# A change to a kernel

A Trainium2 kernel in raw Bass. Each change is traced through the code before it is run; then its result is given, and at the end why.

## The inputs

From the reference program:

~~~python
kernel_name = 'mk_seq_postln_d1_jaxref_r4_90f13b'
_drawn_inputs = setup_inputs
def setup_inputs(seed: int=0):
    np.random.seed(seed)
    _w = jnp.asarray
    def _L0_attn_setup():
        import jax, jax.numpy as jnp
        import numpy as np
        B, L, D = (8, 1024, 256)
        K = 32
        key = jax.random.key(seed)
        kx, kw, kb = jax.random.split(key, 3)
        x = jax.random.normal(kx, (B, L, D), dtype=jnp.float32)
        W = jax.random.normal(kw, (K, D), dtype=jnp.float32) * 0.02
        b = jax.random.normal(kb, (K,), dtype=jnp.float32) * 0.02
        return {'x': x, 'W': W, 'b': b}
    _L0_attn_in = _L0_attn_setup()
    def _L0_ffn_setup():
        import jax, jax.numpy as jnp
        import numpy as np
        E, K = (8, 2)
        DM, DE = (256, 704)
        B, S = (1, 512)
        EPS = 1e-06
        def _rmsnorm(x, w):
            var = jnp.mean(jnp.square(x), axis=-1, keepdims=True)
            return x * jax.lax.rsqrt(var + EPS) * w
        key = jax.random.key(seed)
        kx, kg, k1, k2, k3 = jax.random.split(key, 5)
        def kaiming_uniform(k, shape, fan_in):
            bound = 1.0 / np.sqrt(fan_in)
            return jax.random.uniform(k, shape, jnp.float32, -bound, bound)
        return {'x': jax.random.normal(kx, (B, S, DM), jnp.float32), 'gate_w': kaiming_uniform(kg, (E, DM), DM), 'rms_w': jnp.ones((DM,), jnp.float32), 'W1': kaiming_uniform(k1, (E, DE, DM), DE * DM), 'W2': kaiming_uniform(k2, (E, DE, DM), DE * DM), 'W3': kaiming_uniform(k3, (E, DM, DE), DM * DE)}
    _L0_ffn_in = _L0_ffn_setup()
    _d = {'L0_attn_x': _L0_attn_in['x'], 'L0_attn_W': _L0_attn_in['W'], 'L0_attn_b': _L0_attn_in['b'], 'L0_ffn_gate_w': _L0_ffn_in['gate_w'], 'L0_ffn_rms_w': _L0_ffn_in['rms_w'], 'L0_ffn_W1': _L0_ffn_in['W1'], 'L0_ffn_W2': _L0_ffn_in['W2'], 'L0_ffn_W3': _L0_ffn_in['W3']}
    _x0 = _d['L0_attn_x']
    _d['L0_attn_x'] = jax.random.normal(jax.random.fold_in(jax.random.key(seed), 1), (4, 1024, 256), dtype=_x0.dtype)
    del _x0
    return _d
def setup_inputs(seed=0):
    import zlib
    import numpy as np
    out = dict(_drawn_inputs(seed))
    spreads = {'L0_ffn_rms_w': (1.0, 0.6)}
    factors = {'L0_attn_b': 8.0,
     'L0_ffn_gate_w': 64.0,
     'L0_ffn_W1': 64.0,
     'L0_ffn_W2': 64.0,
     'L0_ffn_W3': 64.0}
    for name, (base, spread) in spreads.items():
        noise = np.random.default_rng([zlib.crc32(name.encode()), seed]).standard_normal(out[name].shape)
        drawn = base * np.exp(spread * noise) if base else spread * noise
        out[name] = jnp.asarray(drawn.astype(out[name].dtype))
    for name, factor in factors.items():
        out[name] = (out[name] * factor).astype(out[name].dtype)
    return out
~~~

## The kernel

This version passes the check below.

~~~python
import concourse.bass as bass
from concourse import mybir
from contextlib import ExitStack
F32 = mybir.dt.float32
BF16 = mybir.dt.bfloat16
I32 = mybir.dt.int32
U32 = mybir.dt.uint32
ALU = mybir.AluOpType
ACT = mybir.ActivationFunctionType
AXX = mybir.AxisListType.X
P = 128
class Chain:
    def __init__(self, eng, sem):
        self.eng, self.sem, self.n, self.shift = eng, sem, 0, None
    def link(self, ins):
        ins.then_inc(self.sem, 1)
        self.n += 1
        self.eng.wait_ge(self.sem, self.n if self.shift is None else self.shift + self.n)
    def enter(self, i, per):
        self.start, self.per, self.shift = self.n, per, i * per
    def leave(self, rounds):
        assert self.n == self.start + self.per, (self.n - self.start, self.per)
        self.n, self.shift = self.start + self.per * rounds, None
def build(nc, x, x_t, band_w_t, band_b, gate_w_t, rms_w, w12, w3_main, w3_tail, out):
    B, L, D = x.shape
    KB = band_b.shape[1]
    E = gate_w_t.shape[1]
    TAIL = w3_tail.shape[1]
    N = B * L
    NT = N // P
    TB = L // P
    KC = D // P
    DE = w12.shape[2] // (2 * KC)
    TOPK = 2
    NC = TOPK * NT
    ST = NC + E - 1
    PAIRS = (ST - 3) // 2
    HALF = DE // 2
    FC = (DE + P - 1) // P
    FOFF = [f * P for f in range(FC - 1)] + [DE - P]
    BW = 160
    EW = 2 * KC * DE
    EW3 = FC * D
    LN_EPS, RMS_EPS = 1e-5, 1e-6
    RB = 8
    assert ST % 2 == 1 and E == 8 and B % 2 == 0 and TB % 4 == 0 and BW >= P + KB and TAIL == DE - (FC - 1) * P
    band_d = nc.dram_tensor("band_d", [NT, P * (BW + 1)], F32).ap()
    y_d = nc.dram_tensor("y_d", [N, D], F32).ap()
    moe_d = nc.dram_tensor("moe_d", [TOPK * N + P, D], F32).ap()
    x_rows = x.rearrange("b (j p) d -> b p j d", p=P)
    out_rows = out.rearrange("b (j p) d -> b p j d", p=P)
    moe_pairs = moe_d[0:TOPK * N, :].rearrange("(k t p) d -> t p k d", k=TOPK, p=P)
    with ExitStack() as ctx:
        def sb(name, shape, dt=F32):
            return ctx.enter_context(nc.sbuf_tensor(name, shape, dt))
        def sem(name):
            return ctx.enter_context(nc.semaphore(name))
        bank = [ctx.enter_context(nc.psum_tensor(f"bank{i}", [P, 512], F32)) for i in range(4)]
        up_ps = ctx.enter_context(nc.psum_tensor("up_ps", [P, 2, 512], F32))
        gate_ps = ctx.enter_context(nc.psum_tensor("gate_ps", [P, 2, 512], F32))
        w12_sb = sb("w12_sb", [P, E * EW])
        w3_sb = sb("w3_sb", [P, E * EW3])
        xt_sb = [w12_sb[:, (E - 2) * EW + p * KC * L:(E - 2) * EW + (p + 1) * KC * L]
                 .rearrange("p (c l) -> p c l", c=KC) for p in range(2)]
        assert 2 * KC * L <= 2 * EW
        tok = sb("tok", [P, B * (TB + 1), D])
        ident = sb("ident", [P, P])
        tri = sb("tri", [P, P], BF16)
        ones = sb("ones", [P, P], BF16)
        zero_b = sb("zero_b", [P, 2 * ST], BF16)
        zeros = sb("zeros", [P, BW + 1])
        iota_p = sb("iota_p", [P, P], BF16)
        iota_s = sb("iota_s", [P, ST], BF16)
        iota_e = sb("iota_e", [P, E])
        row_1 = sb("row_1", [P, 1])
        combo = sb("combo", [P, NC])
        band_wt = sb("band_wt", [P, KC, KB])
        gate_wt = sb("gate_wt", [P, KC, E])
        bias_sb = sb("bias_sb", [P, KB])
        rms_sb = sb("rms_sb", [P, D])
        stats = sb("stats", [P, NT, 6])
        mean = sb("mean", [P, NT])
        rstd = sb("rstd", [P, NT])
        var = sb("var", [P, NT])
        root = sb("root", [P, NT])
        tmp = sb("tmp", [P, NT])
        shift = sb("shift", [P, NT])
        ssq = sb("ssq", [P, NT])
        soft_s = sb("soft_s", [P, TB])
        rl_sb = sb("rl_sb", [P, TB, E])
        top_v = sb("top_v", [P, TB, 8])
        top_i = sb("top_i", [P, TB, 8], U32)
        val = sb("val", [P, NT, TOPK])
        idx_f = sb("idx_f", [P, NT, TOPK])
        mix_w = sb("mix_w", [P, TOPK, NT])
        seg = [sb(f"seg{q}", [P, E]) for q in range(2)]
        seg_n = sb("seg_n", [P, E])
        seg_i = sb("seg_i", [P, E], I32)
        pos_f = sb("pos_f", [P, NC])
        pos_i = sb("pos_i", [P, NC], I32)
        part_i = sb("part_i", [P, NC], I32)
        lo_f = sb("lo_f", [P, NC])
        hi_f = sb("hi_f", [P, NC])
        list_f = sb("list_f", [P, ST])
        list_z = sb("list_z", [P, ST])
        dst_i = sb("dst_i", [P, ST], I32)
        src_i = sb("src_i", [P, ST], I32)
        owner = sb("owner", [P, ST], I32)
        gat_i = [sb(f"gat_i{q}", [P, 1], I32) for q in range(2)]
        sca_i = [sb(f"sca_i{q}", [P, 1], I32) for q in range(2)]
        arena = sb("arena", [P, 3900])
        def carve(at, sizes):
            views = []
            for n, dt, pattern, dims in sizes:
                words = n if dt in (F32, I32) else n // 2
                v = arena[:, at:at + words]
                v = v if dt == F32 else v.bitcast(dt)
                views.append(v.rearrange(pattern, **dims) if pattern else v)
                at += words
            assert at <= 3900, at
            return views
        a = carve(0, [(D, F32, None, {})] * 4 + [(D, F32, "p (c n) -> p c n", dict(c=KC))] * 2
                  + [(TB * KB, F32, "p (j k) -> p j k", dict(k=KB))] * 2
                  + [(2 * P, F32, None, {})] * 6)
        y_sb, yt_sb, prob, band_sb, band_t = a[0:4], a[4:6], a[6:8], a[8:12], a[12:14]
        a = carve(6 * D, [(NC * E, F32, "p (k t e) -> p k t e", dict(k=TOPK, e=E))]
                  + [(NT * E, F32, "p (t e) -> p t e", dict(e=E))] * 2
                  + [(NT * E, BF16, "p (t e) -> p t e", dict(e=E))]
                  + [(P, BF16, None, {})] * RB + [(2 * ST, BF16, "p (a j) -> p a j", dict(a=2))] * RB)
        chosen, scan, picked, oh_lo, oh_hi = a[0], a[1:3], a[3], a[4:4 + RB], a[4 + RB:]
        own_cmp = carve(6 * D, [(ST * E, F32, "p (j e) -> p j e", dict(e=E))])[0]
        a = carve(0, [(D, F32, None, {})] * 2 + [(D, F32, "p (c n) -> p c n", dict(c=KC))] * 2
                  + [(D, F32, None, {})] * 2 + [(DE, F32, None, {})] * 2
                  + [(FC * P, F32, "p (f n) -> p f n", dict(n=P))])
        yg, ygt, o_sb, silu_sb, hid, hid_t = a[0:2], a[2:4], a[4:6], a[6], a[7], a[8]
        pair = carve(0, [(TOPK * D, F32, "p (k d) -> p k d", dict(k=TOPK))] * 4)
        square = carve(14 * D, [(D, F32, None, {})])[0]
        zero_ready = sem("zero_ready")
        const_ready = sem("const_ready")
        consts_in = sem("consts_in")
        band_zeroed = sem("band_zeroed")
        x_in = sem("x_in")
        xt_in = [sem(f"xt_in{q}") for q in range(2)]
        logits_ready = sem("logits_ready")
        logits_used = sem("logits_used")
        shifted = sem("shifted")
        exp_done = sem("exp_done")
        prob_ready = sem("prob_ready")
        skewed = [sem(f"skewed{q}") for q in range(2)]
        band_in = [sem(f"band_in{q}") for q in range(4)]
        bandt_ready = sem("bandt_ready")
        bandt_done = sem("bandt_done")
        mixed = sem("mixed")
        mix_used = sem("mix_used")
        dve_chain = sem("dve_chain")
        dve_tick = sem("dve_tick")
        var_ready = sem("var_ready")
        root_ready = sem("root_ready")
        z_ready = sem("z_ready")
        sq_done = sem("sq_done")
        y_ready = sem("y_ready")
        y_out = [sem(f"y_out{q}") for q in range(4)]
        yt_ready = sem("yt_ready")
        yt_done = sem("yt_done")
        routed = sem("routed")
        router_used = sem("router_used")
        gap_ready = sem("gap_ready")
        gap_exp = sem("gap_exp")
        picked_ready = sem("picked_ready")
        ranks_ready = sem("ranks_ready")
        onehot_ready = sem("onehot_ready")
        onehot_used = sem("onehot_used")
        list_ready = sem("list_ready")
        lists_done = sem("lists_done")
        w3_zeroed = sem("w3_zeroed")
        weights_in = sem("weights_in")
        table_warm = sem("table_warm")
        gat_copied = sem("gat_copied")
        dst_copied = sem("dst_copied")
        pool_tick = sem("pool_tick")
        gathered = [sem(f"gathered{q}") for q in range(2)]
        ygt_ready = sem("ygt_ready")
        ygt_done = sem("ygt_done")
        hid_ps_ready = sem("hid_ps_ready")
        silu_done = sem("silu_done")
        hid_done = sem("hid_done")
        hidt_ready = sem("hidt_ready")
        hidt_done_a = sem("hidt_done_a")
        hidt_done_b = sem("hidt_done_b")
        o_ps_ready = sem("o_ps_ready")
        o_done = sem("o_done")
        scattered = sem("scattered")
        pair_in = [sem(f"pair_in{q}") for q in range(4)]
        pair_used = sem("pair_used")
        var2_ready = sem("var2_ready")
        root2_ready = sem("root2_ready")
        shift_ready = sem("shift_ready")
        normed = sem("normed")
        res_out = sem("res_out")
        block = ctx.enter_context(nc.Block())
        @block.sync
        def _(sp):
            for q in range(4):
                sp.sem_inc(y_out[q], 16)
            sp.dma_start(band_wt[:], band_w_t.rearrange("(c p) k -> p c k", p=P)).then_inc(consts_in, 16)
            sp.dma_start(bias_sb[:], band_b.to_broadcast([P, KB])).then_inc(consts_in, 16)
            sp.dma_start(gate_wt[:], gate_w_t.rearrange("(c p) e -> p c e", p=P)).then_inc(consts_in, 16)
            sp.dma_start(rms_sb[:], rms_w.to_broadcast([P, D])).then_inc(consts_in, 16)
            for b in range(B):
                if b >= 2:
                    sp.wait_ge(logits_ready, b - 1)
                sp.dma_start(xt_sb[b % 2], x_t[:, b * L:(b + 1) * L].rearrange("(c p) l -> p c l", p=P)) \
                    .then_inc(xt_in[b % 2], 16)
                sp.dma_start(tok[:, b * (TB + 1):b * (TB + 1) + TB, :], x_rows[b]).then_inc(x_in, 16)
            def weights(e):
                sp.dma_start(w12_sb[:, e * EW:(e + 1) * EW], w12[e]).then_inc(weights_in, 16)
                sp.dma_start(w3_sb[:, e * EW3:(e + 1) * EW3 - D], w3_main[e]).then_inc(weights_in, 16)
                sp.dma_start(w3_sb[P - TAIL:P, (e + 1) * EW3 - D:(e + 1) * EW3], w3_tail[e]).then_inc(weights_in, 16)
            sp.wait_ge(w3_zeroed, 1)
            for q in range(2):
                sp.wait_ge(skewed[q], 16 + 16 * (B // 2))
            for q in range(4):
                sp.dma_start(band_sb[q][:, 0:BW], band_d[q:q + 1, 0:P * BW].rearrange("a (p c) -> p (a c)", p=P)) \
                    .then_inc(band_in[q], 16)
            with sp.Fori(1, NT // 4) as i:
                for q in range(4):
                    sp.wait_ge(bandt_ready, i * 4 + (q - 3))
                    sp.dma_start(band_sb[q][:, 0:BW],
                                 band_d[bass.ds(i * 4 + q, 1), 0:P * BW].rearrange("a (p c) -> p (a c)", p=P)) \
                        .then_inc(band_in[q], 16)
            for e in range(E):
                weights(e)
            with sp.Fori(0, NT // 4) as i:
                for q in range(4):
                    sp.wait_ge(y_ready, i * 4 + (q + 1))
                    sp.dma_start(y_d[bass.ds((i * 4 + q) * P, P), :], y_sb[q]).then_inc(y_out[q], 16)
            sp.wait_ge(scattered, 16 * ST)
            with sp.Fori(0, B) as b:
                for j in range(TB):
                    sp.wait_ge(pair_used, b * TB + (j + 1))
                    sp.dma_start(pair[j % 4], moe_pairs[bass.ds(b * TB + j, 1)].rearrange("a p k d -> p (a k) d")) \
                        .then_inc(pair_in[j % 4], 16)
            with sp.Fori(0, B) as b:
                sp.wait_ge(normed, b * TB + TB)
                sp.dma_start(out_rows[bass.ds(b, 1)].rearrange("a p j d -> p (a j) d"),
                             tok[:, bass.ds(b * (TB + 1), TB), :]).then_inc(res_out, 16)
            sp.wait_ge(res_out, 16 * B)
        @block.gpsimd
        def _(pool):
            pool.memset(zeros[:], 0.0).then_inc(zero_ready, 1)
            for t in (ident, tri, zero_b):
                pool.memset(t[:], 0.0).then_inc(zero_ready, 1)
            for b in range(B):
                pool.memset(tok[:, b * (TB + 1) + TB, :], 0.0).then_inc(zero_ready, 1)
            for q in range(4):
                pool.memset(band_sb[q][:, BW:2 * P], 0.0).then_inc(zero_ready, 1)
            pool.memset(w3_sb[0:P - TAIL, :].rearrange("p (e f d) -> p e f d", e=E, f=FC)[:, :, FC - 1, :], 0.0) \
                .then_inc(w3_zeroed, 1)
            pool.memset(ones[:], 1.0).then_inc(const_ready, 1)
            for t, step, base, down in ((iota_p, 1, 0, 0), (iota_s, 1, 0, 0), (iota_e, 1, 0, 0),
                                        (row_1, 1, 1, 1), (combo, 1, 0, 0)):
                pool.iota(t[:], pattern=[[step, t.shape[1]]], base=base, channel_multiplier=down,
                          allow_small_or_imprecise_dtypes=True).then_inc(const_ready, 1)
            pool.wait_ge(zero_ready, 4 + B + 4)
            pool.affine_select(out=ident[:], in_=ident[:], compare_op=ALU.not_equal, fill=1.0, base=0,
                               pattern=[[-1, P]], channel_multiplier=1).then_inc(const_ready, 1)
            pool.affine_select(out=tri[:], in_=tri[:], compare_op=ALU.is_ge, fill=1.0, base=0,
                               pattern=[[-1, P]], channel_multiplier=1).then_inc(const_ready, 1)
            def gather(n, q, first=False):
                if not first:
                    pool.wait_ge(ygt_ready, n - 1)
                pool.tensor_copy(gat_i[q][:], src_i[:, bass.ds(n, 1)]).then_inc(gat_copied, 1)
                pool.wait_ge(gat_copied, n + 1)
                pool.sem_inc(pool_tick, 1)
                pool.indirect_dma_start(out=yg[q], out_offset=None, in_=y_d[:, :],
                                        in_offset=bass.IndirectOffsetOnAxis(ap=gat_i[q][:], axis=0)) \
                    .then_inc(gathered[q], 16)
            def scatter(n, q, first=False):
                if not first:
                    pool.wait_ge(scattered, n * 16)
                pool.tensor_copy(sca_i[q][:], dst_i[:, bass.ds(n, 1)]).then_inc(dst_copied, 1)
                pool.wait_ge(dst_copied, n + 1)
                pool.wait_ge(o_done, n + 1)
                pool.sem_inc(pool_tick, 1)
                pool.indirect_dma_start(out=moe_d[:, :],
                                        out_offset=bass.IndirectOffsetOnAxis(ap=sca_i[q][:], axis=0),
                                        in_=o_sb[q], in_offset=None).then_inc(scattered, 16)
            for q in range(4):
                pool.wait_ge(y_out[q], 16 + 16 * (NT // 4))
            pool.wait_ge(lists_done, 1)
            gather(0, 0, first=True)
            gather(1, 1, first=True)
            gather(2, 0)
            scatter(0, 0, first=True)
            gather(3, 1)
            scatter(1, 1)
            gather(4, 0)
            scatter(2, 0)
            with pool.Fori(1, PAIRS) as i:
                gather(i * 2 + 3, 1)
                scatter(i * 2 + 1, 1)
                gather(i * 2 + 4, 0)
                scatter(i * 2 + 2, 0)
            scatter(ST - 2, 1)
            scatter(ST - 1, 0)
        @block.scalar
        def _(act):
            act.wait_ge(zero_ready, 1)
            act.dma_start(band_d.rearrange("t (p c) -> p t c", p=P),
                          zeros[:].rearrange("p (a c) -> p a c", a=1).to_broadcast([P, NT, BW + 1])) \
                .then_inc(band_zeroed, 16)
            for q in range(2):
                act.sem_inc(skewed[q], 16)
            act.activation(root[:, 0:1], zeros[:, 0:1], ACT.Exp).then_inc(table_warm, 1)
            act.wait_ge(band_zeroed, 16)
            with act.Fori(0, B // 2) as i:
                for q in range(2):
                    b = i * 2 + q
                    act.wait_ge(shifted, b + 1)
                    act.activation(prob[q], prob[q], ACT.Exp).then_inc(exp_done, 1)
                    act.wait_ge(prob_ready, b + 1)
                    act.dma_start(band_d[bass.ds(b * TB, TB), :].rearrange("j (p c) -> p j c", p=P)[:, :, 0:KB],
                                  prob[q]).then_inc(skewed[q], 16)
            with act.Fori(0, NT // 2) as i:
                for q in range(2):
                    act.wait_ge(bandt_ready, i * 2 + (q + 1))
                    act.activation(band_t[q], bank[q][:, 0:2 * P], ACT.Copy).then_inc(bandt_done, 1)
            act.wait_ge(var_ready, 1)
            act.activation(root[:], var[:], ACT.Sqrt).then_inc(root_ready, 1)
            with act.Fori(0, B) as b:
                for j in range(TB):
                    act.wait_ge(z_ready, b * TB + (j + 1))
                    act.activation(square, tok[:, bass.ds(b * (TB + 1) + j, 1), :].rearrange("p a d -> p (a d)"),
                                   ACT.Square, accum_out=ssq[:, bass.ds(b * TB + j, 1)]).then_inc(sq_done, 1)
                    act.wait_ge(sq_done, b * TB + (j + 1))
            act.wait_ge(var_ready, 2)
            act.activation(root[:], var[:], ACT.Sqrt).then_inc(root_ready, 1)
            with act.Fori(0, NT // 2) as i:
                for q in range(2):
                    act.wait_ge(yt_ready, i * 2 + (q + 1))
                    act.activation(yt_sb[q].rearrange("p c n -> p (c n)"), bank[q][:, 0:D], ACT.Copy) \
                        .then_inc(yt_done, 1)
            act.wait_ge(gap_ready, 1)
            act.activation(root[:], var[:], ACT.Exp).then_inc(gap_exp, 1)
            act.wait_ge(lists_done, 1)
            act.activation(root[:, 0:1], zeros[:, 0:1], ACT.Silu).then_inc(table_warm, 1)
            def ygt_copy(n, q):
                act.wait_ge(ygt_ready, n + 1)
                act.activation(ygt[q].rearrange("p c n -> p (c n)"), bank[0][:, 0:D], ACT.Copy).then_inc(ygt_done, 1)
            def silu(n):
                act.wait_ge(hid_ps_ready, n + 1)
                act.activation(silu_sb.rearrange("p (a n) -> p a n", a=2), up_ps[:, :, 0:HALF], ACT.Silu) \
                    .then_inc(silu_done, 1)
            def hidt_copy(n):
                act.wait_ge(hidt_ready, n + 1)
                act.activation(hid_t[:, 4:FC, :].rearrange("p f n -> p (f n)"), bank[2][:, 0:(FC - 4) * P], ACT.Copy) \
                    .then_inc(hidt_done_b, 1)
            def out_copy(n, q, first=False):
                act.wait_ge(o_ps_ready, n + 1)
                if not first:
                    act.wait_ge(scattered, n * 16 - 16)
                act.activation(o_sb[q], bank[3][:, 0:D], ACT.Copy).then_inc(o_done, 1)
            ygt_copy(0, 0)
            ygt_copy(1, 1)
            silu(0)
            hidt_copy(0)
            ygt_copy(2, 0)
            silu(1)
            out_copy(0, 0, first=True)
            def tile_pair(i, first=False):
                for u in range(2):
                    n = i * 2 + (1 + u)
                    hidt_copy(n)
                    ygt_copy(n + 2, 1 - u)
                    silu(n + 1)
                    out_copy(n, 1 - u, first=first and u == 0)
            tile_pair(0, first=True)
            with act.Fori(1, PAIRS) as i:
                tile_pair(i)
            hidt_copy(ST - 2)
            silu(ST - 1)
            out_copy(ST - 2, 1)
            hidt_copy(ST - 1)
            out_copy(ST - 1, 0)
            act.activation(root[:, 0:1], zeros[:, 0:1], ACT.Sqrt).then_inc(table_warm, 1)
            act.wait_ge(table_warm, 3)
            with act.Fori(0, B) as b:
                act.wait_ge(var2_ready, b + 1)
                act.activation(root[:, bass.ds(b * TB, TB)], var[:, bass.ds(b * TB, TB)], ACT.Sqrt) \
                    .then_inc(root2_ready, 1)
                act.wait_ge(shift_ready, b + 1)
                for j in range(TB):
                    row = tok[:, bass.ds(b * (TB + 1) + j, 1), :].rearrange("p a d -> p (a d)")
                    act.activation(row, row, ACT.Identity, scale=rstd[:, bass.ds(b * TB + j, 1)],
                                   bias=shift[:, bass.ds(b * TB + j, 1)]).then_inc(normed, 1)
        @block.vector
        def _(dve):
            chain = Chain(dve, dve_chain)
            link = chain.link
            def wide(ap, n):
                m = ap.shape[1]
                return ap.rearrange("p (m o) -> p m o", o=1).to_broadcast([P, m, n])
            def tile_of(b, j):
                return tok[:, bass.ds(b * (TB + 1) + j, 1), :].rearrange("p a d -> p (a d)")
            def col(t, at, n=1):
                return t[:, bass.ds(at, n)]
            def moments(at, n, eps):
                st = stats[:, bass.ds(at, n), :]
                even, odd = st[:, :, 1], st[:, :, 4]
                m, v, t = col(mean, at, n), col(var, at, n), col(tmp, at, n)
                link(dve.tensor_tensor(m, even, odd, ALU.add))
                dve.tensor_scalar(m, m, 0.5, None, ALU.mult)
                link(dve.tensor_tensor(t, even, odd, ALU.subtract))
                link(dve.scalar_tensor_tensor(out=t, in0=t, scalar=0.25, in1=t, op0=ALU.mult, op1=ALU.mult))
                link(dve.tensor_tensor(v, st[:, :, 2], st[:, :, 5], ALU.add))
                link(dve.scalar_tensor_tensor(out=v, in0=v, scalar=1.0 / D, in1=t, op0=ALU.mult, op1=ALU.add))
                return dve.tensor_scalar(v, v, eps, None, ALU.add)
            def inverse_root(at, n):
                r, v, t = col(rstd, at, n), col(var, at, n), col(tmp, at, n)
                link(dve.reciprocal(r, col(root, at, n)))
                link(dve.tensor_tensor(t, r, r, ALU.mult))
                link(dve.tensor_tensor(t, t, v, ALU.mult))
                link(dve.tensor_scalar(t, t, -0.5, 1.5, ALU.mult, ALU.add))
                link(dve.tensor_tensor(r, r, t, ALU.mult))
            dve.sem_inc(logits_used, 2)
            dve.sem_inc(mix_used, 2)
            dve.sem_inc(router_used, 1)
            dve.sem_inc(pair_used, 4)
            dve.wait_ge(consts_in, 64)
            with dve.Fori(0, B // 2) as i:
                chain.enter(i, 10)
                for q in range(2):
                    b = i * 2 + q
                    dve.wait_ge(logits_ready, b + 1)
                    dve.wait_ge(skewed[q], i * 16 + 16)
                    ins = dve.tensor_tensor(prob[q], bank[q][:, 0:TB * KB].rearrange("p (j k) -> p j k", k=KB),
                                            bias_sb[:].rearrange("p (o k) -> p o k", o=1).to_broadcast([P, TB, KB]),
                                            ALU.add)
                    link(ins)
                    link(dve.tensor_reduce(soft_s[:], prob[q], AXX, ALU.max))
                    dve.sem_inc(logits_used, 1)
                    dve.tensor_tensor(prob[q], prob[q], wide(soft_s[:], KB), ALU.subtract).then_inc(shifted, 1)
                    dve.wait_ge(exp_done, b + 1)
                    link(dve.tensor_reduce(soft_s[:], prob[q], AXX, ALU.add))
                    link(dve.reciprocal(soft_s[:], soft_s[:]))
                    link(dve.tensor_tensor(prob[q], prob[q], wide(soft_s[:], KB), ALU.mult))
                    dve.sem_inc(prob_ready, 1)
                chain.leave(B // 2)
            dve.wait_ge(x_in, 16 * B)
            with dve.Fori(0, B) as b:
                for j in range(TB):
                    t = b * TB + j
                    dve.wait_ge(mixed, t + 1)
                    dve.tensor_tensor(tile_of(b, j), tile_of(b, j), bank[2 + j % 2][:, 0:D], ALU.add) \
                        .then_inc(mix_used, 1)
                    dve.wait_ge(mix_used, t + 3)
                    dve.bn_stats(stats[:, bass.ds(t, 1), :].rearrange("p a s -> p (a s)"), tile_of(b, j)) \
                        .then_inc(dve_chain, 1)
            chain.n += NT
            dve.wait_ge(dve_chain, chain.n)
            moments(0, NT, LN_EPS).then_inc(var_ready, 1)
            dve.wait_ge(root_ready, 1)
            inverse_root(0, NT)
            with dve.Fori(0, B) as b:
                for j in range(TB):
                    t = b * TB + j
                    dve.tensor_scalar(tile_of(b, j), tile_of(b, j), col(mean, t), col(rstd, t),
                                      ALU.subtract, ALU.mult).then_inc(z_ready, 1)
            dve.wait_ge(z_ready, NT)
            dve.wait_ge(sq_done, NT)
            dve.tensor_scalar(var[:], ssq[:], 1.0 / D, RMS_EPS, ALU.mult, ALU.add).then_inc(var_ready, 1)
            dve.wait_ge(root_ready, 2)
            inverse_root(0, NT)
            with dve.Fori(0, B) as b:
                chain.enter(b, 3)
                for j in range(TB):
                    t = b * TB + j
                    dve.wait_ge(y_out[j % 4], b * (TB // 4 * 16) + (16 + 16 * (j // 4)))
                    dve.wait_ge(routed, t + 1)
                    dve.scalar_tensor_tensor(out=y_sb[j % 4], in0=tile_of(b, j), scalar=col(rstd, t), in1=rms_sb[:],
                                             op0=ALU.mult, op1=ALU.mult).then_inc(y_ready, 1)
                dve.wait_ge(routed, b * TB + (TB + 4))
                link(dve.tensor_copy(rl_sb[:], up_ps[:, 0, 0:TB * E].rearrange("p (j e) -> p j e", e=E)))
                dve.sem_inc(router_used, 1)
                for j in range(TB):
                    last = dve.max(top_v[:, j, :], rl_sb[:, j, :])
                link(last)
                dve.sem_inc(dve_tick, 1)
                for j in range(TB):
                    last = dve.max_index(top_i[:, j, :], top_v[:, j, :], rl_sb[:, j, :])
                link(last)
                dve.tensor_copy(val[:, bass.ds(b * TB, TB), :], top_v[:, :, 0:TOPK])
                dve.tensor_copy(idx_f[:, bass.ds(b * TB, TB), :], top_i[:, :, 0:TOPK])
            chain.leave(B)
            link(dve.tensor_copy(tmp[:], rstd[:]))
            dve.tensor_tensor(var[:], val[:, :, 1], val[:, :, 0], ALU.subtract).then_inc(gap_ready, 1)
            for k in range(TOPK):
                link(dve.tensor_tensor(chosen[:, k], wide(idx_f[:, :, k], E),
                                       iota_e[:].rearrange("p (o e) -> p o e", o=1).to_broadcast([P, NT, E]),
                                       ALU.is_equal))
            dve.tensor_tensor(picked, chosen[:, 0], chosen[:, 1], ALU.add).then_inc(picked_ready, 1)
            dve.wait_ge(gap_exp, 1)
            link(dve.tensor_scalar(tmp[:], root[:], 2.0, 2.0, ALU.mult, ALU.add))
            link(dve.reciprocal(mix_w[:, 0, :], tmp[:]))
            link(dve.tensor_tensor(mix_w[:, 1, :], root[:], mix_w[:, 0, :], ALU.mult))
            dve.wait_ge(ranks_ready, 1)
            ranks = gate_ps[:, 0, 0:NT * E].rearrange("p (t e) -> p t e", e=E)
            totals = gate_ps[:, 0, NT * E:2 * NT * E].rearrange("p (t e) -> p t e", e=E)
            link(dve.tensor_copy(scan[0], totals))
            now, step = 0, 1
            while step < NT:
                dve.tensor_copy(scan[1 - now][:, 0:step, :], scan[now][:, 0:step, :])
                link(dve.tensor_tensor(scan[1 - now][:, step:, :], scan[now][:, step:, :], scan[now][:, :NT - step, :],
                                       ALU.add))
                now, step = 1 - now, step * 2
            link(dve.tensor_scalar(seg_n[:], scan[now][:, NT - 1, :], float(P - 1), None, ALU.add))
            link(dve.tensor_copy(seg_i[:], seg_n[:]))
            link(dve.tensor_scalar(seg_i[:], seg_i[:], 7, None, ALU.arith_shift_right))
            link(dve.tensor_copy(seg_n[:], seg_i[:]))
            link(dve.tensor_copy(seg[0][:], seg_n[:]))
            cur, step = 0, 1
            while step < E:
                dve.tensor_copy(seg[1 - cur][:, 0:step], seg[cur][:, 0:step])
                link(dve.tensor_tensor(seg[1 - cur][:, step:], seg[cur][:, step:], seg[cur][:, :E - step], ALU.add))
                cur, step = 1 - cur, step * 2
            link(dve.tensor_tensor(seg_n[:], seg[cur][:], seg_n[:], ALU.subtract))
            link(dve.tensor_scalar(seg[1 - cur][:], seg_n[:], float(P), None, ALU.mult))
            link(dve.tensor_tensor(scan[now], scan[now], totals, ALU.subtract))
            link(dve.tensor_tensor(scan[now], scan[now], ranks, ALU.add))
            link(dve.tensor_tensor(scan[now], scan[now],
                                   seg[1 - cur][:].rearrange("p (o e) -> p o e", o=1).to_broadcast([P, NT, E]), ALU.add))
            for k in range(TOPK):
                link(dve.tensor_tensor(chosen[:, k], chosen[:, k], scan[now], ALU.mult))
                link(dve.tensor_reduce(pos_f[:, k * NT:(k + 1) * NT], chosen[:, k], AXX, ALU.add))
            link(dve.tensor_copy(pos_i[:], pos_f[:]))
            link(dve.tensor_scalar(part_i[:], pos_i[:], P - 1, None, ALU.bitwise_and))
            link(dve.tensor_copy(lo_f[:], part_i[:]))
            link(dve.tensor_scalar(part_i[:], pos_i[:], 7, None, ALU.arith_shift_right))
            link(dve.tensor_copy(hi_f[:], part_i[:]))
            with dve.Fori(0, NC // RB) as i:
                for q in range(RB):
                    c = i * RB + q
                    dve.wait_ge(onehot_used, c + 1)
                    dve.tensor_scalar(oh_lo[q], iota_p[:], col(lo_f, c), None, ALU.is_equal)
                    dve.tensor_scalar(oh_hi[q][:, 0, :], iota_s[:], col(hi_f, c), col(combo, c),
                                      ALU.is_equal, ALU.mult)
                    dve.tensor_scalar(oh_hi[q][:, 1, :], iota_s[:], col(hi_f, c), row_1[:],
                                      ALU.is_equal, ALU.mult).then_inc(onehot_ready, 1)
            dve.wait_ge(list_ready, 1)
            lists = gate_ps[:, 1, 0:2 * ST].rearrange("p (a j) -> p a j", a=2)
            link(dve.tensor_scalar(list_z[:], lists[:, 1, :], 0.0, row_1[:], ALU.is_equal, ALU.mult))
            link(dve.tensor_scalar(list_f[:], lists[:, 1, :], 0.0, float(TOPK * N), ALU.is_equal, ALU.mult))
            link(dve.tensor_tensor(list_f[:], list_f[:], list_z[:], ALU.add))
            link(dve.tensor_tensor(list_f[:], list_f[:], lists[:, 1, :], ALU.add))
            link(dve.tensor_scalar(list_z[:], lists[:, 0, :], float(P), -1.0, ALU.mult, ALU.add))
            link(dve.tensor_tensor(list_f[:], list_f[:], list_z[:], ALU.add))
            link(dve.tensor_copy(dst_i[:], list_f[:]))
            dve.tensor_scalar(src_i[:], dst_i[:], N - 1, None, ALU.bitwise_and)
            link(dve.tensor_tensor(own_cmp, wide(iota_s[:], E),
                                   seg_n[:].rearrange("p (o e) -> p o e", o=1).to_broadcast([P, ST, E]), ALU.is_ge))
            link(dve.tensor_reduce(list_f[:], own_cmp, AXX, ALU.add))
            link(dve.tensor_scalar(list_f[:], list_f[:], -1.0, None, ALU.add))
            dve.tensor_copy(owner[:], list_f[:]).then_inc(lists_done, 1)
            def gated(n):
                dve.wait_ge(silu_done, n + 1)
                dve.tensor_tensor(hid.rearrange("p (a n) -> p a n", a=2), silu_sb.rearrange("p (a n) -> p a n", a=2),
                                  gate_ps[:, :, 0:HALF], ALU.mult).then_inc(hid_done, 1)
            def hidt_copy(n):
                dve.wait_ge(hidt_ready, n + 1)
                dve.tensor_copy(hid_t[:, 0:4, :].rearrange("p f n -> p (f n)"), bank[1][:]).then_inc(hidt_done_a, 1)
            gated(0)
            hidt_copy(0)
            gated(1)
            with dve.Fori(0, PAIRS) as i:
                for u in range(2):
                    hidt_copy(i * 2 + (1 + u))
                    gated(i * 2 + (2 + u))
            hidt_copy(ST - 2)
            gated(ST - 1)
            hidt_copy(ST - 1)
            with dve.Fori(0, B) as b:
                chain.enter(b, 2 * TB + 1 + 5 + 5 + 1)
                for j in range(TB):
                    t = b * TB + j
                    buf = pair[j % 4]
                    dve.wait_ge(pair_in[j % 4], b * (TB // 4 * 16) + (16 + 16 * (j // 4)))
                    link(dve.scalar_tensor_tensor(out=tile_of(b, j), in0=buf[:, 0, :],
                                                  scalar=mix_w[:, 0, bass.ds(t, 1)], in1=tile_of(b, j),
                                                  op0=ALU.mult, op1=ALU.add))
                    link(dve.scalar_tensor_tensor(out=tile_of(b, j), in0=buf[:, 1, :],
                                                  scalar=mix_w[:, 1, bass.ds(t, 1)], in1=tile_of(b, j),
                                                  op0=ALU.mult, op1=ALU.add))
                    dve.sem_inc(pair_used, 1)
                    last = dve.bn_stats(stats[:, bass.ds(t, 1), :].rearrange("p a s -> p (a s)"), tile_of(b, j))
                link(last)
                moments(b * TB, TB, LN_EPS / 4).then_inc(var2_ready, 1)
                dve.wait_ge(root2_ready, b + 1)
                inverse_root(b * TB, TB)
                cs = col(shift, b * TB, TB)
                link(dve.tensor_tensor(cs, col(mean, b * TB, TB), col(rstd, b * TB, TB), ALU.mult))
                dve.tensor_scalar(cs, cs, -1.0, None, ALU.mult).then_inc(shift_ready, 1)
            chain.leave(B)
        @block.tensor
        def _(pe):
            pe.sem_inc(routed, 4)
            pe.sem_inc(onehot_used, RB)
            pe.wait_ge(const_ready, 8)
            pe.wait_ge(consts_in, 64)
            with pe.Fori(0, B // 2) as i:
                for q in range(2):
                    pe.wait_ge(xt_in[q], i * 16 + 16)
                    pe.wait_ge(logits_used, i * 2 + (q + 1))
                    for j in range(TB):
                        for c in range(KC):
                            last = pe.matmul(bank[q][:, j * KB:(j + 1) * KB], xt_sb[q][:, c, j * P:(j + 1) * P],
                                             band_wt[:, c, :], start=(c == 0), stop=(c == KC - 1))
                    last.then_inc(logits_ready, 1)
            def band_transposes(b, j):
                pe.wait_ge(band_in[j % 4], b * (TB // 4 * 16) + (16 + 16 * (j // 4)))
                for h in range(2):
                    last = pe.transpose(bank[j % 2][:, h * P:(h + 1) * P], band_sb[j % 4][:, h * P:(h + 1) * P], ident[:])
                last.then_inc(bandt_ready, 1)
            pe.wait_ge(logits_used, 2 + B)
            pe.wait_ge(x_in, 16 * B)
            pe.wait_ge(zero_ready, 4 + B + 4)
            with pe.Fori(0, B) as b:
                band_transposes(b, 0)
                for j in range(TB):
                    t = b * TB + j
                    if j + 1 < TB:
                        band_transposes(b, j + 1)
                    pe.wait_ge(bandt_done, t + 1)
                    pe.wait_ge(mix_used, t + 1)
                    for h in range(2):
                        last = pe.matmul(bank[2 + j % 2][:, 0:D], band_t[j % 2][:, h * P:(h + 1) * P],
                                         tok[:, bass.ds(b * (TB + 1) + (j + h), 1), :].rearrange("p a d -> p (a d)"),
                                         start=(h == 0), stop=(h == 1))
                    last.then_inc(mixed, 1)
            def y_transposes(b, j):
                pe.wait_ge(y_ready, b * TB + (j + 1))
                for c in range(KC):
                    last = pe.transpose(bank[j % 2][:, c * P:(c + 1) * P], y_sb[j % 4][:, c * P:(c + 1) * P], ident[:])
                last.then_inc(yt_ready, 1)
            with pe.Fori(0, B) as b:
                y_transposes(b, 0)
                pe.wait_ge(router_used, b + 1)
                for j in range(TB):
                    if j + 1 < TB:
                        y_transposes(b, j + 1)
                    pe.wait_ge(yt_done, b * TB + (j + 1))
                    for c in range(KC):
                        last = pe.matmul(up_ps[:, 0, j * E:(j + 1) * E], yt_sb[j % 2][:, c, :], gate_wt[:, c, :],
                                         start=(c == 0), stop=(c == KC - 1))
                    last.then_inc(routed, 1)
            pe.wait_ge(picked_ready, 1)
            flat = picked.rearrange("p t e -> p (t e)")
            pe.matmul(gate_ps[:, 0, 0:NT * E], tri[:], flat, start=True, stop=True)
            pe.matmul(gate_ps[:, 0, NT * E:2 * NT * E], ones[:], flat, start=True, stop=True).then_inc(ranks_ready, 1)
            lists = gate_ps[:, 1, 0:2 * ST]
            pe.matmul(lists, zero_b[:, 0:P], zero_b[:], start=True, stop=False)
            with pe.Fori(0, NC // RB) as i:
                for q in range(RB):
                    pe.wait_ge(onehot_ready, i * RB + (q + 1))
                    pe.matmul(lists, oh_lo[q], oh_hi[q].rearrange("p a j -> p (a j)"), start=False, stop=False) \
                        .then_inc(onehot_used, 1)
            pe.matmul(lists, zero_b[:, 0:P], zero_b[:], start=False, stop=True).then_inc(list_ready, 1)
            def transpose_rows(q, rnd):
                pe.wait_ge(gathered[q], rnd * 16 + 16)
                for c in range(KC):
                    last = pe.transpose(bank[0][:, c * P:(c + 1) * P], yg[q][:, c * P:(c + 1) * P], ident[:])
                last.then_inc(ygt_ready, 1)
            def up_and_gate(n, q):
                e = pe.value_load(owner[0:1, bass.ds(n, 1)], min_val=0, max_val=E - 1)
                pe.wait_ge(ygt_done, n + 1)
                for m, ps in ((0, up_ps), (1, gate_ps)):
                    for h in range(2):
                        for c in range(KC):
                            last = pe.matmul(ps[:, h, 0:HALF], ygt[q][:, c, :],
                                             w12_sb[:, bass.ds(e * EW + ((m * KC + c) * DE + h * HALF), HALF)],
                                             start=(c == 0), stop=(c == KC - 1))
                last.then_inc(hid_ps_ready, 1)
            def transpose_hidden(n):
                pe.wait_ge(hid_done, n + 1)
                for f in range(FC):
                    ps = bank[1 + f // 4][:, f % 4 * P:(f % 4 + 1) * P]
                    last = pe.transpose(ps, hid[:, FOFF[f]:FOFF[f] + P], ident[:])
                last.then_inc(hidt_ready, 1)
            def down(n, first=False):
                e = pe.value_load(owner[0:1, bass.ds(n, 1)], min_val=0, max_val=E - 1)
                pe.wait_ge(hidt_done_a, n + 1)
                pe.wait_ge(hidt_done_b, n + 1)
                if not first:
                    pe.wait_ge(o_done, n)
                for f in range(FC):
                    last = pe.matmul(bank[3][:, 0:D], hid_t[:, f, :], w3_sb[:, bass.ds(e * EW3 + f * D, D)],
                                     start=(f == 0), stop=(f == FC - 1))
                last.then_inc(o_ps_ready, 1)
            pe.wait_ge(lists_done, 1)
            pe.wait_ge(weights_in, 16 * 3 * E)
            transpose_rows(0, 0)
            pe.wait_ge(ygt_done, 1)
            transpose_rows(1, 0)
            up_and_gate(0, 0)
            transpose_hidden(0)
            up_and_gate(1, 1)
            transpose_rows(0, 1)
            down(0, first=True)
            with pe.Fori(0, PAIRS) as i:
                for u in range(2):
                    n = i * 2 + (1 + u)
                    transpose_hidden(n)
                    up_and_gate(n + 1, u)
                    transpose_rows(1 - u, i + (1 + u))
                    down(n)
            transpose_hidden(ST - 2)
            up_and_gate(ST - 1, 0)
            down(ST - 2)
            transpose_hidden(ST - 1)
            down(ST - 1)
def kernel(L0_attn_x, L0_attn_W, L0_attn_b, L0_ffn_gate_w, L0_ffn_rms_w, L0_ffn_W1, L0_ffn_W2, L0_ffn_W3):
    import numpy as np
    import concourse.bacc as bacc
    from concourse.bass_utils import run_bass_kernel_spmd
    x = np.asarray(L0_attn_x)
    D = x.shape[2]
    E, DE, _ = np.shape(L0_ffn_W1)
    kc, main = D // P, DE // P * P
    both = np.stack([np.asarray(L0_ffn_W1), np.asarray(L0_ffn_W2)], axis=1)
    w12 = both.transpose(0, 3, 1, 2).reshape(E, kc, P, 2, DE).transpose(0, 2, 3, 1, 4).reshape(E, P, 2 * kc * DE)
    w3 = np.asarray(L0_ffn_W3).transpose(0, 2, 1)
    w3_main = w3[:, :main].reshape(E, main // P, P, D).transpose(0, 2, 1, 3).reshape(E, P, main // P * D)
    arrays = {
        "x": x,
        "x_t": x.reshape(-1, D).T,
        "band_w_t": np.asarray(L0_attn_W).T,
        "band_b": np.asarray(L0_attn_b)[None, :],
        "gate_w_t": np.asarray(L0_ffn_gate_w).T,
        "rms_w": np.asarray(L0_ffn_rms_w)[None, :],
        "w12": w12,
        "w3_main": w3_main,
        "w3_tail": w3[:, main:],
    }
    arrays = {k: np.ascontiguousarray(v) for k, v in arrays.items()}
    nc = bacc.Bacc("TRN2", target_bir_lowering=False, num_devices=1)
    args = [nc.dram_tensor(k, v.shape, mybir.dt.from_np(v.dtype), kind="ExternalInput").ap() for k, v in arrays.items()]
    out = nc.dram_tensor("out", x.shape, F32, kind="ExternalOutput").ap()
    build(nc, *args, out)
    return run_bass_kernel_spmd(nc, [arrays], core_ids=[0]).results[0]["out"]
~~~

## The check

Each version is built for the chip and then run in the instruction-level simulator with its race detector on. The run must end, and the outputs must be finite and agree with the reference within bounds. A version can fail by a data race, a semaphore race, a deadlock, NaN or inf, wrong values, a read of memory that it has not written, or a refusal by the build. The simulator fills memory that was never written with NaN and refuses most reads of bytes that still belong to an earlier tile.

## Change 1, to the kernel above

~~~diff
--- before.py
+++ after.py
@@ -472,7 +472,7 @@
             dve.wait_ge(root_ready, 2)
             inverse_root(0, NT)
             with dve.Fori(0, B) as b:
-                chain.enter(b, 3)
+                chain.enter(b, 4)
                 for j in range(TB):
                     t = b * TB + j
                     dve.wait_ge(y_out[j % 4], b * (TB // 4 * 16) + (16 + 16 * (j // 4)))
@@ -490,9 +490,8 @@
                     last = dve.max_index(top_i[:, j, :], top_v[:, j, :], rl_sb[:, j, :])
                 link(last)
                 dve.tensor_copy(val[:, bass.ds(b * TB, TB), :], top_v[:, :, 0:TOPK])
-                dve.tensor_copy(idx_f[:, bass.ds(b * TB, TB), :], top_i[:, :, 0:TOPK])
+                link(dve.tensor_copy(idx_f[:, bass.ds(b * TB, TB), :], top_i[:, :, 0:TOPK]))
             chain.leave(B)
-            link(dve.tensor_copy(tmp[:], rstd[:]))
             dve.tensor_tensor(var[:], val[:, :, 1], val[:, :, 0], ALU.subtract).then_inc(gap_ready, 1)
             for k in range(TOPK):
                 link(dve.tensor_tensor(chosen[:, k], wide(idx_f[:, :, k], E),
~~~

### Trace

1. The diff, hunk by hunk.
   - `chain.enter(b, 3)` becomes `chain.enter(b, 4)`: the per-trip count and register shift for `dve_chain` in the router loop.
   - The `idx_f` copy is wrapped in `link(...)`: an increment of `dve_chain` and a wait on Vector, once per trip. The buffers are still `top_i` and `idx_f`.
   - `link(dve.tensor_copy(tmp[:], rstd[:]))` after the loop goes: one write of `tmp`, one read of `rstd`, one increment and one wait.

2. Does the count agree with the assertion in `leave`? `assert self.n == self.start + self.per` needs four links per trip. The body holds `link(dve.tensor_copy(rl_sb...))`, `link(last)` after `dve.max`, `link(last)` after `dve.max_index`, and the new one. The `for j in range(TB)` loops hold no `link`, so they add none. That is 4 against 4, and the assertion holds.

3. The semaphore values by hand, calling `start` S.
   - Trip b=0 waits for S+1, S+2, S+3, S+4.
   - Trip b=2 has shift 8 and waits for S+9 to S+12, after exactly 8 earlier increments.
   - Trip b=3 (B=4) waits for S+13 to S+16.
   - `leave(B)` sets n to S+16, and 16 increments were made.

   The next link, on `chosen[:, 0]`, waits for S+17, which its own increment meets. Previously the loop gave 12 and the `tmp` copy a 13th, so later values rise by 3. All of them are computed from `self.n`, and nothing else waits on `dve_chain` except `dve.wait_ge(dve_chain, chain.n)`, which precedes this loop. Each wait can be met only by the increments issued before it on one queue, so no wait is left short or ambiguous.

4. Who waited through the removed instruction? It had one wait, on its own completion. Behind it come `dve.tensor_tensor(var[:], val[:, :, 1], val[:, :, 0], ...)`, reading `val`, and the `chosen` compares, reading `idx_f`. For `idx_f`, the copy of trip 3 now carries the increment that S+16 waits for, and trips 0 to 2 were waited on before it.

5. Is `val` covered, given that its copy stays unlinked? The order is the `val` copy, the `idx_f` copy with its increment, then the wait. The Trainium skill's PSUM page gives the Vector queue as strict FIFO, and its VectorE page says the next op starts after the pipe drains. That page also warns that the drain alone does not make an adjacent read-after-write safe, and names a semaphore or one intervening op as removing the hazard. Here both stand between the `val` copy and its reader: the `idx_f` copy and its completion wait. The suspicion of a stale `val` is closed by the wait for S+16.

6. Did anything read the removed `tmp` value? After the loop, the first use is `dve.tensor_scalar(tmp[:], root[:], 2.0, 2.0, ...)`, a full overwrite from `root`, guarded by `gap_exp`. Then `reciprocal` reads that. Later `moments` writes `tmp` columns before reading them. Earlier `tmp` accesses in `inverse_root(0, NT)` are linked. The copied value was dead.

7. Was the removed link holding `var` or `rstd`? `var` is overwritten by the gap subtract. Its last readers are the second Sqrt on ACT, closed by `dve.wait_ge(root_ready, 2)`, and the linked product in `inverse_root`. `rstd` is next written in the final loop, long after many linked instructions, so the `y_sb` reads of it are finished.

8. The added wait inside the loop: can it stall another engine in a cycle? It depends only on the `idx_f` copy just issued, which needs `top_i`, already waited on. `router_used` is incremented earlier in the trip, so PE's wait for it in trip b+1 does not depend on the added wait. No cycle forms. Rewrites of `top_v` and `top_i` in the next trip follow a completed read.

9. Operand legality: the copy itself is unaltered, uint32 to fp32 in SBUF. No space changes.

10. Weighing: no fault was found. The riskiest access is the gap subtract's read of `val`, closed by the linked `idx_f` copy that follows the `val` copy in the queue. The version is expected to pass.

Verdict before the run: it passes the check (chance of passing: 96 in 100).

### Result

The version passed the check.

## Why change 1 passed

A near version failed with a data race:

~~~text
RaceCondition: Single-core race (core 0)
READ(val) without proper synchronization with prior op WRITE(val) which is DVE instruction #245, but this READ is only synchronized with DVE instructions through #244.
Prior Instruction I-1554 : DVE TensorCopy out=[dt.float32@val_set:R[DVE_tmp_1559][[64, 128], [1, 16]]] in=[dt.float32@top_v_set:[[64, 128], [8, 8], [1, 2]]] 
Current Instruction I-1566 : DVE TensorTensor out=[dt.float32@var_set:[[32, 128], [1, 32]]] in=[dt.float32@val_set+1:[[64, 128], [2, 32]], dt.float32@val_set:[[64, 128], [2, 32]]] op=AluOpType.subtract  update:S[gap_ready]++1
~~~

From that version to this one:

~~~diff
--- before.py
+++ after.py
@@ -473,5 +473,5 @@
             inverse_root(0, NT)
             with dve.Fori(0, B) as b:
-                chain.enter(b, 3)
+                chain.enter(b, 4)
                 for j in range(TB):
                     t = b * TB + j
@@ -491,5 +491,5 @@
                 link(last)
                 dve.tensor_copy(val[:, bass.ds(b * TB, TB), :], top_v[:, :, 0:TOPK])
-                dve.tensor_copy(idx_f[:, bass.ds(b * TB, TB), :], top_i[:, :, 0:TOPK])
+                link(dve.tensor_copy(idx_f[:, bass.ds(b * TB, TB), :], top_i[:, :, 0:TOPK]))
             chain.leave(B)
             dve.tensor_tensor(var[:], val[:, :, 1], val[:, :, 0], ALU.subtract).then_inc(gap_ready, 1)
~~~

The place most likely to break is the gap subtract, which reads `val[:, :, 1]` and `val[:, :, 0]` right after the loop. The `val` copy carries no increment of its own. The removed `link(dve.tensor_copy(tmp[:], rstd[:]))` had supplied the wait between them: its increment came after both copies in Vector's queue, and Vector waited for it before the subtract.

Now `link(dve.tensor_copy(idx_f[...], ...))` supplies it. It is issued after the `val` copy, and its wait stands before the subtract. Each trip has four links, matching `chain.enter(b, 4)`; the last wait is for the start value plus 16, which 16 increments meet.

The near version lacked both edits. Its message says the READ of `val` was synchronized only through DVE instruction #244 while the WRITE was #245. #244 is likely the linked `max_index`, the last waited instruction before the `val` copy. One wait on a later increment therefore covers #245. The deciding rule fits the message: on Vector a read needs a wait that reaches the producer, or an explicit drain, even though both are on one engine. The Trainium skill's VectorE page agrees that the drain alone does not suffice. The removed copy's data was dead: `tmp` is overwritten from `root` before any read.

The trace in hindsight. The forecast was right. Step 5 decided it: the `val` copy is unlinked, and the wait on the following `idx_f` copy covers it. The near version's message confirms that without such a wait this very read is refused. Step 6 rightly showed the removed copy to be dead, and the counts of step 3 hold: S+16 after four trips, against S+12 before, or S+13 with the `tmp` copy.

Step 5 leaned partly on the Trainium skill's remark that one intervening op removes the hazard; the near version also had the `idx_f` copy in between and the checker still refused it, so for the checker the intervening copy does not count, and here it is the wait that does. Whether the near version would go wrong on a chip is not run.

To carry over. When a dead instruction that carries a semaphore wait is removed, list the unlinked reads and writes just ahead of it and find, for each later access that conflicts with one of them, another wait that reaches it, such as one on an increment carried by a compute instruction (not a bare `sem_inc`) issued after it, or an explicit drain; then recount the per-trip increments against the loop's constant.
